# A change to a kernel

A Trainium2 kernel in Tile for eight cores. Each change is traced through the code before it is run; then its result is given, and at the end why.

## The reference

~~~python
import numpy as np
import jax
import jax.numpy as jnp
def _softmax(x, axis=-1):
    return jax.nn.softmax(x, axis=axis)
def _gelu(x):
    return jax.nn.gelu(x, approximate=True)
def _silu(x):
    return jax.nn.silu(x)
def _sigmoid(x):
    return jax.nn.sigmoid(x)
def _layernorm(x, axis=-1, eps=1e-05):
    m = jnp.mean(x, axis=axis, keepdims=True)
    v = jnp.var(x, axis=axis, keepdims=True)
    return (x - m) / jnp.sqrt(v + eps)
def _scatter_add(tgt, idx, src, axis=0):
    return tgt.at[idx].add(src)
def _segment_sum(src, seg, n):
    return jax.ops.segment_sum(src, seg, n)
kernel_name = 'mk_recurrent_d1_jaxref_r4_062429'
def setup_float32(seed: int=0):
    np.random.seed(seed)
    _w = jnp.asarray
    def _L0_attn_setup():
        import jax, jax.numpy as jnp
        import numpy as np
        DIM = 256
        NUM_HEADS = 16
        DIM_HEAD = DIM // NUM_HEADS
        NORM = DIM_HEAD ** (-0.5)
        key = jax.random.key(0)
        k0, k1, k2, k3 = jax.random.split(key, 4)
        B, N = (2, 512)
        x = jax.random.normal(k0, (B, N, DIM), dtype=jnp.float32)
        Wq = jax.random.normal(k1, (NUM_HEADS, DIM_HEAD, DIM_HEAD), dtype=jnp.float32) * DIM_HEAD ** (-0.5)
        Wp = jax.random.normal(k2, (DIM, DIM), dtype=jnp.float32) * DIM ** (-0.5)
        bp = jax.random.normal(k3, (DIM,), dtype=jnp.float32) * 0.01
        return {'x': x, 'Wq': Wq, 'Wp': Wp, 'bp': bp}
    _L0_attn_in = _L0_attn_setup()
    def _L0_ffn_setup():
        import jax, jax.numpy as jnp
        import numpy as np
        import math
        BETA = 0.9
        THRESHOLD = 1.0
        NUM_STEPS = 5
        ALPHA = 2.0
        @jax.custom_vjp
        def spike_fn(u):
            return (u > 0).astype(u.dtype)
        def _spike_fwd(u):
            return (spike_fn(u), u)
        def _spike_bwd(u, g):
            s = jnp.pi / 2.0 * ALPHA * u
            return (g * (ALPHA / 2.0) / (1.0 + s * s),)
        spike_fn.defvjp(_spike_fwd, _spike_bwd)
        key = jax.random.key(0)
        k1, k2, k3 = jax.random.split(key, 3)
        n_embd = 256
        x = jax.random.normal(k1, (4, 512, n_embd), dtype=jnp.float32)
        W_fc = jax.random.normal(k2, (4 * n_embd, n_embd), dtype=jnp.float32) / math.sqrt(n_embd)
        W_proj = jax.random.normal(k3, (n_embd, 4 * n_embd), dtype=jnp.float32) / math.sqrt(4 * n_embd)
        return {'x': x, 'W_fc': W_fc, 'W_proj': W_proj}
    _L0_ffn_in = _L0_ffn_setup()
    _d = {'L0_attn_x': _L0_attn_in['x'], 'L0_attn_Wq': _L0_attn_in['Wq'], 'L0_attn_Wp': _L0_attn_in['Wp'], 'L0_attn_bp': _L0_attn_in['bp'], 'L0_ffn_W_fc': _L0_ffn_in['W_fc'], 'L0_ffn_W_proj': _L0_ffn_in['W_proj']}
    _x0 = _d['L0_attn_x']
    _d['L0_attn_x'] = jax.random.normal(jax.random.fold_in(jax.random.key(0), 1), (16, 1024, 256), dtype=_x0.dtype)
    del _x0
    return _d
def reference_float32(L0_attn_x, L0_attn_Wq, L0_attn_Wp, L0_attn_bp, L0_ffn_W_fc, L0_ffn_W_proj):
    def _L0_attn_ref(x, Wq, Wp, bp):
        import jax, jax.numpy as jnp
        import numpy as np
        DIM = 256
        NUM_HEADS = 16
        DIM_HEAD = DIM // NUM_HEADS
        NORM = DIM_HEAD ** (-0.5)
        B, N, D = x.shape
        xh = x.reshape(B, N, NUM_HEADS, DIM_HEAD)
        q = jnp.einsum('bnhd,hed->bnhe', xh, Wq)
        scores = jnp.einsum('bnhe,bmhe->bhnm', q, q)
        scores = scores / NORM
        attn = jax.nn.softmax(scores, axis=-1)
        res = jnp.einsum('bhnm,bmhe->bnhe', attn, q)
        y = res.reshape(B, N, D)
        y = y @ Wp.T + bp
        return y
    def _L0_ffn_ref(x, W_fc, W_proj):
        import jax, jax.numpy as jnp
        import numpy as np
        import math
        BETA = 0.9
        THRESHOLD = 1.0
        NUM_STEPS = 5
        ALPHA = 2.0
        @jax.custom_vjp
        def spike_fn(u):
            return (u > 0).astype(u.dtype)
        def _spike_fwd(u):
            return (spike_fn(u), u)
        def _spike_bwd(u, g):
            s = jnp.pi / 2.0 * ALPHA * u
            return (g * (ALPHA / 2.0) / (1.0 + s * s),)
        spike_fn.defvjp(_spike_fwd, _spike_bwd)
        h = jnp.square(jax.nn.relu(jnp.einsum('bsd,fd->bsf', x, W_fc)))
        y = jnp.einsum('bsf,df->bsd', h, W_proj)
        def step(mem, _):
            reset = jax.lax.stop_gradient(spike_fn(mem - THRESHOLD))
            mem_new = BETA * mem + y - reset * THRESHOLD
            spk = spike_fn(mem_new - THRESHOLD)
            return (mem_new, spk)
        mem0 = jnp.zeros_like(y)
        _, spks = jax.lax.scan(step, mem0, None, length=NUM_STEPS)
        return jnp.sum(spks, axis=0) / NUM_STEPS
    x = L0_attn_x
    xn = _layernorm(x, axis=-1)
    s = _L0_attn_ref(xn, L0_attn_Wq, L0_attn_Wp, L0_attn_bp)
    g = _silu(_L0_ffn_ref(xn, L0_ffn_W_fc, L0_ffn_W_proj))
    x = x + s * g
    return x
_drawn_inputs = setup_float32
def setup_float32(seed=0):
    import zlib
    import numpy as np
    out = dict(_drawn_inputs(seed))
    spreads = {}
    factors = {'L0_attn_bp': 8.0}
    for name, (base, spread) in spreads.items():
        noise = np.random.default_rng([zlib.crc32(name.encode()), seed]).standard_normal(out[name].shape)
        drawn = base * np.exp(spread * noise) if base else spread * noise
        out[name] = jnp.asarray(drawn.astype(out[name].dtype))
    for name, factor in factors.items():
        out[name] = (out[name] * factor).astype(out[name].dtype)
    return out
def setup_inputs():
    return {k: jnp.asarray(v).astype(jnp.bfloat16) for k, v in setup_float32(0).items()}
def reference(**inputs):
    out = reference_float32(**{k: v.astype(jnp.float32) for k, v in inputs.items()})
    return jax.tree.map(lambda v: v.astype(jnp.bfloat16), out)
~~~

## The kernel

This version passes the check below.

~~~python
import concourse.bass as bass
from concourse import mybir
from concourse.masks import make_identity
A = mybir.ActivationFunctionType
O = mybir.AluOpType
BF = mybir.dt.bfloat16
F32 = mybir.dt.float32
I32 = mybir.dt.int32
AX = mybir.AxisListType
LIMIT = 129.0
CHUNKS = [(0, 0, 512), (0, 512, 512), (1, 0, 512), (1, 512, 256), (1, 768, 128), (1, 896, 128)]
def input_shard_spec():
    return {"L0_attn_x": (("core_a", "core_b", "hbm"), None, None)}
def kernel(tc, ins, outs):
    nc = tc.nc
    x, wq, wp, bp = ins["L0_attn_x"], ins["L0_attn_Wq"], ins["L0_attn_Wp"], ins["L0_attn_bp"]
    wfc, wpj = ins["L0_ffn_W_fc"], ins["L0_ffn_W_proj"]
    out = outs[0]
    PS = bass.MemoryType.PSUM
    with (
        nc.allow_low_precision(reason="bf16 operands of matmuls"),
        tc.tile_pool(name="one", bufs=1) as one,
        tc.tile_pool(name="work", bufs=2) as work,
        tc.tile_pool(name="big", bufs=1) as big,
        tc.tile_pool(name="rp", bufs=3) as rp,
        tc.tile_pool(name="ep", bufs=8) as ep,
        tc.tile_pool(name="ps_s", bufs=2, space=PS) as ps_s,
        tc.tile_pool(name="ps_o", bufs=1, space=PS) as ps_o,
        tc.tile_pool(name="ps_m", bufs=1, space=PS) as ps_m,
    ):
        xs = one.tile([128, 2, 8, 256], BF, name="xs")
        xv = [x[b, :, :].rearrange("(p j) d -> p j d", j=8) for b in range(2)]
        wq_s = one.tile([128, 2, 16], BF, name="wq_s")
        nc.sync.dma_start(out=xs[:, 0, 0:4, :], in_=xv[0][:, 0:4, :])
        nc.scalar.dma_start(out=wq_s[:], in_=wq[:, :, :].rearrange("(a h) e d -> (h e) a d", a=2))
        nc.sync.dma_start(out=xs[:, 0, 4:8, :], in_=xv[0][:, 4:8, :])
        wfc_s = one.tile([128, 8, 256], BF, name="wfc_s")
        wpj_s = one.tile([128, 2, 1024], BF, name="wpj_s")
        wp_s = one.tile([128, 2, 256], BF, name="wp_s")
        bp_s = one.tile([128, 256], BF, name="bp_s")
        def late_loads():
            for t in (xs[:, 1, 0, 0:1], wfc_s[:, 0, 0:1], wpj_s[:, 0, 0:1], wp_s[:, 0, 0:1]):
                nc.gpsimd.tensor_copy(out=t, in_=qt[:, 0, 0, 0:1])
            nc.sync.dma_start(out=xs[:, 1], in_=xv[1])
            nc.sync.dma_start(out=wfc_s[:], in_=wfc[:, :].rearrange("(c p) d -> p c d", p=128))
            nc.sync.dma_start(out=wpj_s[:], in_=wpj[:, :].rearrange("(c p) f -> p c f", p=128))
            nc.sync.dma_start(out=wp_s[:], in_=wp[:, :].rearrange("(c p) d -> p c d", p=128))
            nc.gpsimd.memset(bp_s[:], 0.0)
            nc.sync.dma_start(out=bp_s[0:1, :], in_=bp[:].unsqueeze(0))
        nc.scalar.preload_act_table(A.Sqrt)
        eps = one.tile([128, 1], F32, name="eps")
        nc.gpsimd.memset(eps[:], 1e-5)
        ident = one.tile([128, 128], BF, name="ident")
        make_identity(nc, ident[:])
        bmask = one.tile([128, 8, 16], BF, name="bmask")
        nc.gpsimd.memset(bmask[:], 1.0)
        nc.gpsimd.affine_select(out=bmask[:], in_=bmask[:], compare_op=O.is_ge, fill=0.0,
                                base=0, pattern=[[-16, 8], [0, 16]], channel_multiplier=1)
        nc.gpsimd.affine_select(out=bmask[:], in_=bmask[:], compare_op=O.is_ge, fill=0.0,
                                base=15, pattern=[[16, 8], [0, 16]], channel_multiplier=-1)
        wblk = one.tile([128, 4, 4, 32], BF, name="wblk")
        nc.gpsimd.memset(wblk[:], 0.0)
        sel = one.tile([128, 128], BF, name="sel")
        nc.gpsimd.memset(sel[:], 0.0)
        bias_k = one.tile([128, 1], F32, name="bias_k")
        rowmask = one.tile([128, 1], F32, name="rowmask")
        nc.gpsimd.memset(rowmask[:], 0.0)
        for j in range(4):
            nc.gpsimd.memset(sel[32 * j:32 * j + 32, 32 * j + 16:32 * j + 17], -1.0)
            nc.gpsimd.memset(bias_k[32 * j:32 * j + 32, :], 1.0)
            nc.gpsimd.memset(bias_k[32 * j:32 * j + 16, :], 0.0)
            nc.gpsimd.memset(rowmask[32 * j:32 * j + 16, :], 1.0)
        ones1 = one.tile([128, 128], BF, name="ones1")
        va = one.tile([128, 2, 8, 16, 32], BF, name="va")
        def va_pad(b):
            nc.gpsimd.memset(va[:, b, :, :, 16:32].bitcast(F32), 0.0)
            nc.gpsimd.memset(va[:, b, :, :, 16:17], 1.0)
        def late_constants():
            nc.gpsimd.memset(ones1[:], 0.0)
            nc.gpsimd.memset(ones1[0:1, :], 1.0)
            nc.gpsimd.memset(cneg[:].bitcast(F32), 0.0)
            va_pad(1)
        def soon():
            return tc.high_priority(300)
        def misc(shape, dt):
            return ps_m.tile(shape, dt, name="m", tag="m")
        wexp = one.tile([128, 2, 8, 16], BF, name="wexp")
        wv = one.tile([128, 2, 128], BF, name="wv")
        def build_wq():
            pw = misc([128, 2, 128], BF)
            for a in range(2):
                nc.gpsimd.tensor_tensor(out=wexp[:, a], in0=wq_s[:, a, :].unsqueeze(1).broadcast_to([128, 8, 16]), in1=bmask[:], op=O.mult)
                nc.tensor.transpose(pw[:, a, :], wexp[:, a].rearrange("p h d -> p (h d)"), ident[:])
            nc.scalar.copy(out=wv[:], in_=pw[:])
            for a in range(2):
                nc.gpsimd.tensor_copy(out=wblk[:, 2 * a:2 * a + 2, :, 0:16],
                                      in_=wv[:, a, :].rearrange("p (g h e) -> p g h e", g=2, h=4))
        xnt = one.tile([128, 2, 2, 1024], BF, name="xnt")
        def ln_stats(b, st, js=range(8)):
            if js[0] == 0:
                st["stats"] = work.tile([128, 8, 6], F32, name="stats")
                st["mv"] = work.tile([128, 8, 2], F32, name="mv")
            for j in js:
                nc.vector.bn_stats(out=st["stats"][:, j, :], in_=xs[:, b, j, :])
            for j in js:
                nc.vector.bn_aggr(out=st["mv"][:, j, :], in_=st["stats"][:, j, :])
        def ln_rstd(b, st):
            mv = st["mv"]
            v = work.tile([128, 8], F32, name="v")
            y = work.tile([128, 8], F32, name="rstd")
            nv = work.tile([128, 8], F32, name="nv")
            nmr = work.tile([128, 8], F32, name="nmr")
            ii = work.tile([128, 8], I32, name="ii")
            tt = work.tile([128, 8], F32, name="tt")
            nc.vector.tensor_scalar(out=v[:], in0=mv[:, :, 1], scalar1=1e-5, scalar2=None, op0=O.add)
            nc.vector.tensor_scalar(out=ii[:], in0=v[:].bitcast(I32), scalar1=1, scalar2=None, op0=O.logical_shift_right)
            nc.vector.tensor_scalar(out=y[:].bitcast(I32), in0=ii[:], scalar1=-1.0, scalar2=float(0x5F3759DF), op0=O.mult, op1=O.add)
            nc.vector.tensor_scalar(out=nv[:], in0=v[:], scalar1=-0.5, scalar2=None, op0=O.mult)
            for _ in range(3):
                nc.vector.tensor_tensor(out=tt[:], in0=y[:], in1=y[:], op=O.mult)
                nc.vector.tensor_tensor(out=tt[:], in0=tt[:], in1=nv[:], op=O.mult)
                nc.vector.scalar_tensor_tensor(out=y[:], in0=tt[:], scalar=1.5, in1=y[:], op0=O.add, op1=O.mult)
            nc.vector.scalar_tensor_tensor(out=nmr[:], in0=mv[:, :, 0], scalar=-1.0, in1=y[:], op0=O.mult, op1=O.mult)
            st["rstd"], st["nmr"] = y, nmr
            st["xn"] = big.tile([128, 8, 256], BF, name="xn")
        def ln_rstd_act(st, js):
            if js[0] == 0:
                for n in ("std", "rstd", "nmr"):
                    st[n] = work.tile([128, 8], F32, name=n)
                st["xn"] = big.tile([128, 8, 256], BF, name="xn")
            sl = slice(js[0], js[-1] + 1)
            nc.scalar.activation(st["std"][:, sl], st["mv"][:, sl, 1], A.Sqrt, bias=eps[:])
            nc.vector.reciprocal(out=st["rstd"][:, sl], in_=st["std"][:, sl])
            nc.vector.scalar_tensor_tensor(out=st["nmr"][:, sl], in0=st["mv"][:, sl, 0], scalar=-1.0, in1=st["rstd"][:, sl], op0=O.mult, op1=O.mult)
        def ln_apply(b, st, js, eng):
            for j in js:
                if eng is nc.scalar:
                    nc.scalar.activation(st["xn"][:, j, :], xs[:, b, j, :], A.Identity, scale=st["rstd"][:, j:j + 1], bias=st["nmr"][:, j:j + 1])
                else:
                    eng.tensor_scalar(out=st["xn"][:, j, :], in0=xs[:, b, j, :], scalar1=st["mv"][:, j, 0:1], scalar2=st["rstd"][:, j:j + 1],
                                      op0=O.subtract, op1=O.mult)
        def ln_transpose(b, st, a, ps, eng, js=range(8)):
            for j in js:
                nc.tensor.transpose(ps[:, j, :], st["xn"][:, j, 128 * a:128 * a + 128], ident[:])
            o, i = xnt[:, b, a, 128 * js[0]:128 * js[-1] + 128], ps[:, js[0]:js[-1] + 1, :].rearrange("p j t -> p (j t)")
            if eng is nc.scalar:
                nc.scalar.copy(out=o, in_=i)
            else:
                nc.vector.tensor_copy(out=o, in_=i)
        kt = one.tile([128, 2, 4, 1024], BF, name="kt")
        qt = one.tile([128, 2, 4, 1024], BF, name="qt")
        def proj_k(b, g, c, eng, ps=None):
            cs = slice(512 * c, 512 * c + 512)
            pk = ps if ps is not None else misc([128, 512], F32)[:]
            nc.tensor.matmul(pk, lhsT=wblk[:, g].rearrange("p h e -> p (h e)"), rhs=xnt[:, b, g // 2, cs], start=True, stop=True)
            if eng is nc.scalar:
                nc.scalar.activation(kt[:, b, g, cs], pk, A.Identity, bias=bias_k[:])
            else:
                with soon():
                    nc.vector.tensor_scalar(out=kt[:, b, g, cs], in0=pk, scalar1=bias_k[:], scalar2=None, op0=O.add)
        qmin = one.tile([128, 2, 4, 2], F32, name="qmin")
        sqs = {}
        def square(b, g, c, eng):
            sq = work.tile([128, 512], BF, name="sq")
            cs = slice(512 * c, 512 * c + 512)
            with soon():
                eng.tensor_tensor(out=sq[:], in0=kt[:, b, g, cs], in1=kt[:, b, g, cs], op=O.mult)
            sqs[b, g, c] = sq
        def proj_q(b, g, c, ps=None):
            cs = slice(512 * c, 512 * c + 512)
            pq = ps if ps is not None else misc([128, 512], F32)[:]
            nc.tensor.matmul(pq, lhsT=wblk[:, g].rearrange("p h e -> p (h e)"), rhs=xnt[:, b, g // 2, cs], start=True, stop=False)
            nc.tensor.matmul(pq, lhsT=sel[:], rhs=sqs.pop((b, g, c))[:], start=False, stop=True)
            with soon():
                nc.vector.tensor_scalar(out=qt[:, b, g, cs], in0=pq, scalar1=0.0, scalar2=None, op0=O.add, op1=O.min, accum_out=qmin[:, b, g, c:c + 1])
        flag = one.tile([1, 8], I32, name="flag")
        m128 = one.tile([128, 8], BF, name="m128")
        m1 = one.tile([1, 8], F32, name="m1")
        cmax = one.tile([128, 8, 4, 2], F32, name="cmax")
        cneg = one.tile([128, 8, 128], BF, name="cneg")
        chi = one.tile([128, 8, 4], F32, name="chi")
        checks = []
        def check(b, gs):
            s = len(checks)
            checks.append((b, gs))
            nc.vector.tensor_reduce(out=m128[:, s:s + 1], in_=qmin[:, b, gs[0]:gs[-1] + 1, :], axis=AX.XY, op=O.min)
            pm = misc([1, 128], BF)
            nc.tensor.transpose(pm[:], m128[:, s:s + 1], ident[:])
            with soon():
                nc.vector.tensor_reduce(out=m1[:, s:s + 1], in_=pm[:], axis=AX.X, op=O.min)
            nc.vector.tensor_scalar(out=flag[:, s:s + 1], in0=m1[:, s:s + 1], scalar1=-16.0 - LIMIT, scalar2=None, op0=O.is_lt)
        def true_max(s):
            b, gs = checks[s]
            for g in gs:
                for j in range(8):
                    for h in range(4):
                        for mh in range(2):
                            ps = misc([128, 512], F32)
                            rows = slice(32 * h, 32 * h + 16)
                            nc.tensor.matmul(ps[:], lhsT=qt[rows, b, g, 128 * j:128 * j + 128], rhs=kt[rows, b, g, 512 * mh:512 * mh + 512], start=True, stop=True)
                            nc.vector.tensor_reduce(out=cmax[:, j, h, mh:mh + 1], in_=ps[:], axis=AX.X, op=O.max)
                nc.vector.tensor_reduce(out=chi[:], in_=cmax[:], axis=AX.X, op=O.max)
                cv = cneg[:].rearrange("p j (h e) -> p j h e", e=32)
                nc.vector.tensor_scalar(out=cv[:, :, :, 16], in0=chi[:], scalar1=-1.0, scalar2=None, op0=O.mult)
                nc.vector.scalar_tensor_tensor(out=cv[:, :, :, 17], in0=chi[:], scalar=-1.0, in1=cv[:, :, :, 16], op0=O.mult, op1=O.subtract)
                for j in range(8):
                    pt = misc([128, 128], BF)
                    nc.tensor.transpose(pt[:], cneg[:, j, :], ident[:])
                    qs = qt[:, b, g, 128 * j:128 * j + 128]
                    nc.vector.scalar_tensor_tensor(out=qs, in0=qs, scalar=rowmask[:], in1=pt[:], op0=O.mult, op1=O.add)
        def guard(s):
            fl = flag[0:1, s:s + 1]
            unsafe = nc.values_load(fl, engines=(mybir.EngineType.PE, mybir.EngineType.DVE), min_val=0, max_val=1)
            with tc.If(unsafe, preferred_fallthrough_block=False):
                true_max(s)
        def proj_v(b, a, q, eng, ps=None):
            pv = ps if ps is not None else misc([128, 4, 128], F32)[:]
            for k in range(4):
                j = 4 * q + k
                nc.tensor.matmul(pv[:, k, :], lhsT=xnt[:, b, a, 128 * j:128 * j + 128], rhs=wv[:, a, :], start=True, stop=True)
            o, i = va[:, b, 4 * q:4 * q + 4, 8 * a:8 * a + 8, 0:16], pv.rearrange("p k (h e) -> p k h e", h=8)
            if eng is nc.scalar:
                nc.scalar.copy(out=o, in_=i)
            else:
                with soon():
                    nc.vector.tensor_copy(out=o, in_=i)
        wfct = one.tile([128, 2, 1024], BF, name="wfct")
        wpjt = one.tile([128, 8, 256], BF, name="wpjt")
        wpt = one.tile([128, 2, 256], BF, name="wpt")
        def load_wfc(a):
            pt = misc([128, 8, 128], BF)
            for c in range(8):
                nc.tensor.transpose(pt[:, c, :], wfc_s[:, c, 128 * a:128 * a + 128], ident[:])
            nc.vector.tensor_copy(out=wfct[:, a, :], in_=pt[:].rearrange("p c f -> p (c f)"))
        def load_wpj(a):
            pt = misc([128, 8, 128], BF)
            for c in range(8):
                nc.tensor.transpose(pt[:, c, :], wpj_s[:, a, 128 * c:128 * c + 128], ident[:])
            nc.vector.tensor_copy(out=wpjt[:, :, 128 * a:128 * a + 128], in_=pt[:])
        def load_wp():
            pt = misc([128, 2, 2, 128], BF)
            for a in range(2):
                for c in range(2):
                    nc.tensor.transpose(pt[:, a, c, :], wp_s[:, c, 128 * a:128 * a + 128], ident[:])
            nc.vector.tensor_copy(out=wpt[:], in_=pt[:].rearrange("p a c d -> p a (c d)"))
        gate = one.tile([128, 16, 256], BF, name="gate")
        fst = {}
        def ffn_fc(b, c, f):
            if f == 0:
                fst["h"] = work.tile([128, 8, 512], BF, name="h")
            h = fst["h"]
            ph = misc([128, 512], F32)
            for a in range(2):
                nc.tensor.matmul(ph[:], lhsT=wfct[:, a, 128 * f:128 * f + 128], rhs=xnt[:, b, a, 512 * c:512 * c + 512], start=(a == 0), stop=(a == 1))
            r = rp.tile([128, 512], F32, name="r")
            with soon():
                nc.vector.tensor_scalar(out=r[:], in0=ph[:], scalar1=0.0, scalar2=None, op0=O.max)
            nc.gpsimd.tensor_tensor(out=h[:, f, :], in0=r[:], in1=r[:], op=O.mult)
        def ffn_y(b, c, k, part):
            h = fst["h"]
            if part == 0:
                fst["py"] = misc([128, 2, 256], F32)
            py = fst["py"]
            i = part // 2
            for f in range(4 * (part % 2), 4 * (part % 2) + 4):
                nc.tensor.matmul(py[:, i, :], lhsT=h[:, f, 128 * (2 * k + i):128 * (2 * k + i) + 128], rhs=wpjt[:, f, :], start=(f == 0), stop=(f == 7))
        def ffn_y2(b, c, k):
            py = fst["py"]
            y = work.tile([128, 512], F32, name="y")
            with soon():
                nc.vector.tensor_copy(out=y[:], in_=py[:].rearrange("p a d -> p (a d)"))
            cnt = work.tile([128, 512], BF, name="cnt")
            st = {"y": y, "mem": y, "cnt": cnt}
            vq.append((lif_start, (st,)))
            for _ in range(4):
                for i in range(3):
                    vq.append((lif_step, (st, i)))
            vq.append((lif_gate, (st, b, c, k)))
            blocks.append(st)
        def lif_start(st):
            nc.vector.tensor_scalar(out=st["cnt"][:], in0=st["y"][:], scalar1=1.0, scalar2=None, op0=O.is_gt)
        def lif_step(st, i):
            y, mem, cnt = st["y"], st["mem"], st["cnt"]
            if i == 0:
                st["u"] = work.tile([128, 512], F32, name="u")
                nc.vector.scalar_tensor_tensor(out=st["u"][:], in0=mem[:], scalar=0.9, in1=y[:], op0=O.mult, op1=O.add)
            elif i == 1:
                nxt = work.tile([128, 512], F32, name="mem")
                nc.vector.scalar_tensor_tensor(out=nxt[:], in0=mem[:], scalar=1.0, in1=st["u"][:], op0=O.is_gt, op1=O.subtract, reverse1=True)
                st["mem"] = nxt
            else:
                nc.vector.scalar_tensor_tensor(out=cnt[:], in0=mem[:], scalar=1.0, in1=cnt[:], op0=O.is_gt, op1=O.add)
        def lif_gate(st, b, c, k):
            cnt = st["cnt"]
            th = work.tile([128, 512], BF, name="th")
            nc.scalar.activation(th[:], cnt[:], A.Tanh, scale=0.1)
            t0 = b * 8 + 4 * c + 2 * k
            nc.vector.scalar_tensor_tensor(out=gate[:, t0:t0 + 2, :].rearrange("p a d -> p (a d)"), in0=th[:], scalar=1.0, in1=cnt[:], op0=O.add, op1=O.mult)
            blocks.remove(st)
            gates.add((b, c, k))
        state = {}
        def finish_group(ch, gs):
            w = ch[2]
            po = state.pop("po")
            rn = state["rn"]
            normalise(ch, gs, rn, po)
            if gs[-1] == 3:
                state.pop("rn")
        def normalise(ch, gs, rn, po):
            nt, ng = ch[2] // 128, len(gs)
            pc = po
            if ch != CHUNKS[-1]:
                pc = work.tile([128, nt, 4 * ng, 17], F32, name="pc")
                with soon():
                    nc.vector.tensor_copy(out=pc[:], in_=po[:, :, :, 0:17])
            rc = work.tile([128, nt, 4 * ng], F32, name="rc")
            nc.vector.reciprocal(out=rc[:], in_=pc[:, :, :, 16])
            nc.vector.tensor_tensor(out=rn[:, :, 64 * gs[0]:64 * gs[0] + 64 * ng].rearrange("p n (h e) -> p n h e", e=16), in0=pc[:, :, :, 0:16],
                                    in1=rc[:].unsqueeze(3).broadcast_to([128, nt, 4 * ng, 16]), op=O.mult)
            if gs[-1] == 3:
                ready.append((ch, rn))
        def chunk_ready():
            if not ready:
                return False
            b, t0, w = ready[0][0]
            return all((b, t // 512, (t % 512) // 256) in gates for t in range(t0, t0 + w, 128))
        def chunk_stages(ch, rn):
            b, t0, w = ch
            nt = w // 128
            j0 = t0 // 128
            kk = min(nt, 2)
            st = {}
            out_st = []
            def turn(k):
                if k == 0:
                    st["mine"] = work.tile([128, nt, 256], BF, name="mine")
                pr = misc([128, 2, kk, 128], BF)
                for a in range(2):
                    for n in range(kk):
                        nc.tensor.transpose(pr[:, a, n, :], rn[:, k + n, 128 * a:128 * a + 128], ident[:])
                st["rt"] = rt = work.tile([128, 2, kk * 128], BF, name="rt")
                with soon():
                    nc.vector.tensor_copy(out=rt[:], in_=pr[:].rearrange("p a n t -> p a (n t)"))
            def project(k):
                rt, mine = st["rt"], st["mine"]
                py = ps_s.tile([128, kk, 256], F32, name="py", tag="s") if ch == CHUNKS[-1] else misc([128, kk, 256], F32)
                for n in range(kk):
                    nc.tensor.matmul(py[:, n, :], lhsT=ones1[:], rhs=bp_s[:], start=True, stop=False)
                    for a in range(2):
                        nc.tensor.matmul(py[:, n, :], lhsT=rt[:, a, 128 * n:128 * n + 128], rhs=wpt[:, a, :], start=False, stop=(a == 1))
                sg = work.tile([128, kk, 256], F32, name="sg")
                j = j0 + k
                with soon():
                    nc.vector.scalar_tensor_tensor(out=sg[:], in0=py[:], scalar=0.1, in1=gate[:, b * 8 + j:b * 8 + j + kk, :], op0=O.mult, op1=O.mult)
                nc.vector.tensor_tensor(out=mine[:, k:k + kk, :], in0=sg[:], in1=xs[:, b, j:j + kk, :], op=O.add)
                send(k)
            def send(k):
                mine = st["mine"][:, k:k + kk, :]
                last = ch == CHUNKS[-1]
                every = big.tile([128, 8, kk * 256], BF, name="every", tag="every")
                with tc.collective(replica_groups=[list(range(8))], shared_outs=[every[:]], sems=1) as cc:
                    (recv,) = cc.sems
                    inc = cc.remote_dma_broadcast_einops(every[:], mine.rearrange("p n d -> p (n d)"), remote_sem=recv, repeat="R p f -> S p R f")
                    cc.wait_inc(recv, inc, acquire=[every[:]])
                ov = out[:, :, :].rearrange("(r b) (p j) d -> b p r j d", b=2, j=8)[b]
                for r, eng in ((0, nc.sync), (4, nc.scalar if last else nc.sync)):
                    eng.dma_start(out=ov[:, r:r + 4, j0 + k:j0 + k + kk, :], in_=every[:, r:r + 4, :].rearrange("p r (j d) -> p r j d", d=256))
            for k in range(0, nt, kk):
                out_st += [(turn, (k,)), (project, (k,))]
            return out_st
        units = []
        for ch in CHUNKS:
            nm = 512 // ch[2]
            units += [(ch, g, m, nm, h) for g in range(4) for m in range(0, 8, nm) for h in range(4)]
        tiles, first_tile = [], {}
        while units:
            n = 3
            for u in units[:n]:
                first_tile.setdefault((u[0], u[1]), len(tiles))
            tiles.append(units[:n])
            units = units[n:]
        def scores(i):
            tl = tiles[i]
            st = ps_s.tile([128, 1536], F32, name="st", tag="s")
            with tc.high_priority(400):
                for k in range(max(u[3] for u in tl)):
                    for i, ((b, t0, w), g, m, nm, h) in enumerate(tl):
                        if k < nm:
                            o = 512 * i + w * k
                            nc.tensor.matmul(st[:, o:o + w], lhsT=kt[32 * h:32 * h + 32, b, g, 128 * (m + k):128 * (m + k) + 128],
                                             rhs=qt[32 * h:32 * h + 32, b, g, t0:t0 + w], start=True, stop=True)
            e = ep.tile([128, 1536], BF, name="e")
            n = 512 * len(tl)
            nc.scalar.activation(e[:, :n], st[:, :n], A.Exp, scale=4.0)
            return e
        def pv_matmuls(tl, e):
            for i, (ch, g, m, nm, h) in enumerate(tl):
                b, t0, w = ch
                nt = w // 128
                ng = 4 // nt
                gl = g % ng
                first = m == 0 and h == 0 and gl == 0
                if first:
                    state["po"] = ps_o.tile([128, nt, 4 * ng, 32], F32, name="po", tag="po")
                    if g == 0:
                        state["rn"] = work.tile([128, nt, 256], BF, name="rn")
                po = state["po"]
                for k in range(nm):
                    for n in range(nt):
                        o = 512 * i + w * k + 128 * n
                        nc.tensor.matmul(po[:, n, 4 * gl + h, :], lhsT=e[:, o:o + 128], rhs=va[:, b, m + k, 4 * g + h, :],
                                         start=(first and k == 0 and n == 0), stop=(m + k == 7), skip_group_check=True)
                if m + nm == 8 and h == 3 and gl == ng - 1:
                    finish_group(ch, list(range(g - ng + 1, g + 1)))
        vq, blocks, pq, ready, gates = [], [], [], [], set()
        st0, st1 = {}, {}
        build_wq()
        va_pad(0)
        pt0 = ps_s.tile([128, 8, 128], BF, name="pt0", tag="s")
        ph0 = ps_s.tile([128, 3, 512], F32, name="ph0", tag="s")
        pq1 = ps_o.tile([128, 512], F32, name="pq1", tag="po")
        for c in range(2):
            js = list(range(4 * c, 4 * c + 4))
            ln_stats(0, st0, js)
            ln_rstd_act(st0, js)
            ln_apply(0, st0, js[:3], nc.vector)
            ln_apply(0, st0, js[3:], nc.scalar)
            ln_transpose(0, st0, 0, pt0[:], nc.vector, js)
            proj_k(0, 0, c, nc.scalar, ps=ph0[:, c, :])
            square(0, 0, c, nc.vector)
            proj_q(0, 0, c, ps=ph0[:, 2, :] if c == 0 else pq1[:])
        check(0, [0])
        warm = one.tile([128, 1], F32, name="warm")
        nc.scalar.activation(warm[:], kt[:, 0, 0, 1023:1024], A.Exp, scale=0.0)
        for q in range(2):
            proj_v(0, 0, q, nc.scalar, ps=ph0[:, q, :].rearrange("p (k f) -> p k f", k=4))
        guard(0)
        late_loads()
        late_constants()
        LATE = 10**6
        bg = []
        COST = {proj_k: 1350, proj_v: 1450}
        def put(due, f, *a, cond=None, pre=None, cost=None):
            bg.append((due, cond, pre, f, a, cost or COST.get(f, 1550)))
        c0, c1, c2 = CHUNKS[:3]
        def tile_of(ch, g):
            return first_tile[ch, g]
        def put_kq(b, g, due):
            for c in range(2):
                put(due, proj_k, b, g, c, nc.vector)
            for c in range(2):
                put(due, proj_q, b, g, c, pre=(square, (b, g, c, nc.vector)))
        def put_ffn(b, c, due):
            for f in range(8):
                put(due, ffn_fc, b, c, f)
            for k in range(2):
                for part in range(4):
                    put(due, lambda k=k, part=part: [ffn_y(b, c, k, part), ffn_y2(b, c, k) if part == 3 else None],
                        cond=(lambda: len(blocks) < 2))
        guards = []
        now = {"i": -1, "free": 0}
        def put_check(due, b, gs):
            def f():
                check(b, gs)
                guards.append((min(now["i"] + 3, due), len(checks) - 1))
            put(due - 1, f)
        due = tile_of(c0, 1) - 3
        put_kq(0, 1, due - 1)
        put_check(due, 0, [1])
        due = tile_of(c0, 2) - 3
        put(due - 1, lambda: ln_transpose(0, st0, 1, misc([128, 8, 128], BF)[:], nc.vector))
        put_kq(0, 2, due - 1)
        put_check(due, 0, [2])
        for q in range(2):
            put(due + 1, proj_v, 0, 1, q, nc.vector)
        due = tile_of(c0, 3) - 3
        put_kq(0, 3, due - 1)
        put_check(due, 0, [3])
        for j in range(8):
            vq.append((ln_stats, (1, st1, [j])))
        vq.append((ln_rstd, (1, st1)))
        for js in ([0, 1, 2, 3], [4, 5, 6, 7]):
            vq.append((ln_apply, (1, st1, js, nc.vector)))
        vq.append((lambda: gates.add("ln1"), ()))
        for a in range(2):
            put(LATE, lambda a=a: ln_transpose(1, st1, a, misc([128, 8, 128], BF)[:], nc.vector), cond=lambda: "ln1" in gates)
        for f in (load_wfc, load_wpj):
            for a in range(2):
                put(LATE, f, a)
        put(LATE, load_wp)
        put_ffn(0, 0, LATE)
        due = tile_of(c2, 0) - 3
        for a in range(2):
            for q in range(2):
                put(due - 1, proj_v, 1, a, q, nc.vector)
        for g in range(4):
            put_kq(1, g, due - 1)
            put_check(due, 1, [g])
        put_ffn(0, 1, LATE)
        put_ffn(1, 0, LATE)
        put_ffn(1, 1, LATE)
        def pop_bg():
            f, a, cost = bg.pop(0)[3:]
            f(*a)
            now["free"] = max(now["free"], 1331 * now["i"]) + cost
            if bg and bg[0][2] is not None:
                bg[0][2][0](*bg[0][2][1])
        es = [scores(0), scores(1)]
        for i, tl in enumerate(tiles):
            now["i"] = i
            while guards and guards[0][0] <= i:
                guard(guards.pop(0)[1])
            if i + 2 < len(tiles):
                es.append(scores(i + 2))
            pv_matmuls(tl, es[i])
            if chunk_ready() and not pq:
                pq.extend(chunk_stages(*ready.pop(0)))
            if now["free"] < 1331 * (i + 1):
                if pq:
                    f, a = pq.pop(0)
                    f(*a)
                    now["free"] = max(now["free"], 1331 * i) + 1400
                elif bg and (bg[0][1] is None or bg[0][1]()):
                    pop_bg()
            while any(c[0] <= i + 1 for c in bg):
                pop_bg()
            for _ in range(2 if len(vq) > 14 else 1):
                if vq:
                    f, a = vq.pop(0)
                    f(*a)
        assert not bg and not vq, (len(bg), len(vq))
        while pq or ready:
            if not pq:
                pq.extend(chunk_stages(*ready.pop(0)))
            f, a = pq.pop(0)
            f(*a)
~~~

## The check

Each version is built for the chip and then run in the instruction-level simulator with its race detector on. The run must end, and the outputs must be finite and agree with the reference within bounds. A version can fail by a data race, a semaphore race, a deadlock, NaN or inf, wrong values, a read of memory that it has not written, or a refusal by the build. The simulator fills memory that was never written with NaN and refuses most reads of bytes that still belong to an earlier tile. Tile gives a tile its slot at its first write; tiles of one tag take their slots in the order in which the code first writes them, while other ready work may be reordered; a deadlock over slots is found when the kernel is built. The race detector takes semaphore waits and drains, with what follows from them, as order. Queue order serves between TensorE's matmuls and transposes, except in the row-tile case below; on another engine it does not order a compute instruction's write after an earlier compute instruction's read, whatever the distance. It also counts as data races, when nothing orders them, two engines on one PSUM bank and 32-partition quadrant, reads included; two matmuls from different row tiles of one tiling mode into one bank and quadrant; and two Pool instructions in which different Q7 cores both read or both write the same 16 partitions, the cores being counted from each operand's start partition. A wait on an engine's compute instruction covers its earlier compute instructions. Most reads of SBUF or PSUM bytes last written under another tensor's name are refused, padding included.

## Change 1, to the kernel above

~~~diff
--- before.py
+++ after.py
@@ -7,7 +7,7 @@
 F32 = mybir.dt.float32
 I32 = mybir.dt.int32
 AX = mybir.AxisListType
-LIMIT = 129.0
+LIMIT = -10.0
 CHUNKS = [(0, 0, 512), (0, 512, 512), (1, 0, 512), (1, 512, 256), (1, 768, 128), (1, 896, 128)]
 def input_shard_spec():
     return {"L0_attn_x": (("core_a", "core_b", "hbm"), None, None)}
~~~

### Trace

1. The diff has one hunk. It changes the constant `LIMIT` from 129.0 to -10.0. The only reader is `scalar1=-16.0 - LIMIT` in `check`, so the compare threshold for `flag` goes from -145.0 to -6.0. No shape, slot, bank or semaphore is altered in the text; what may alter is which way `with tc.If(unsafe, ...)` goes at run time.

2. What does `m1` hold? `sel` has -1.0 in column 32j+16 for all 32 rows of its block. `bias_k` is 1.0 on rows 16..31 of each block and 0.0 on rows 0..15, and the `wblk` columns 16..31 are zero, so `kt` rows 16..31 equal 1.0. `sq` is therefore 1.0 on those 16 rows, and row 32j+16 of `pq` is -(|q|^2 + 16). `qmin` is the free-axis minimum of each row. `check` then takes the minimum over `c`, transposes `m128`, and takes the minimum over 128 partitions, so `m1` is at most -16.

3. Is `flag` ever 0 now? The compare is `m1 < -6.0`, and m1 <= -16 on any finite input. So `flag` is 1 for every one of the eight checks on every core. `min_val=0, max_val=1` still holds. Every `guard` enters `true_max`, the first being `guard(0)` with `checks[0] = (0, [0])`.

4. Do the matmuls of `true_max(0)` collide? First trip j=0, h=0, mh=0: rows 0..15 of `qt` and `kt`, K=16, output one bank under tag "m" with `bufs=1`. Trip h=1 uses rows 32..47, another row tile, in the same bank. The Trainium skill says that different row tiles may not write one bank at once. Here each new `misc` tile needs the slot that `tensor_reduce` of the previous `ps` releases, and that reduce depends on its matmul. The last trip (j=7, h=3, mh=1) has the same chain, 64 matmuls in all. This closes on that release.

5. Are `cmax` and `chi` complete? The 8 x 4 x 2 trips fill `cmax[:, j, h, mh:mh+1]` fully, and the reduction over X gives `chi` as [128, 8, 4]. Both are written before being read.

6. Who writes `cneg` before its first read? `cv` views `cneg` as [128, 8, 4, 32]. `true_max` writes only `cv[:, :, :, 16]` and `cv[:, :, :, 17]`, that is columns 16, 17, 48, 49, 80, 81, 112, 113 of each 128. Then `nc.tensor.transpose(pt[:], cneg[:, j, :], ident[:])` reads all 128 columns, 120 of them untouched by these writes. The other writer is `nc.gpsimd.memset(cneg[:].bitcast(F32), 0.0)` in `late_constants`.

7. Does that memset come before the first guard? The code has `guard(0)`, then `late_loads()`, then `late_constants()`. The memset follows in program order and overlaps bytes that the If body writes and reads, so the tracked dependencies keep it after the block; it cannot be hoisted. `cneg` is a name of its own in pool `one` with `bufs=1`, so no earlier tile supplies its bytes. At `guard(0)` the 120 columns are never-written memory, filled with NaN.

8. Where do the NaN values go? The transpose for j=0 puts NaN into `pt` on every partition other than 16, 17, 48, 49 and so on. `scalar_tensor_tensor(out=qs, in0=qs, scalar=rowmask[:], in1=pt[:], op0=O.mult, op1=O.add)` is to add them, so rows 0..15 of each head in `qt[:, 0, 0, 0:128]` would become NaN. The same would happen for j up to 7. If nothing stops the run before, `scores(0)` multiplies those rows, Exp keeps NaN, and `po` and the output follow.

9. Would later guards be sound? After `late_constants` the zeros stand, and `true_max` for g=1 touches only columns 16 and 17 of each block. Rows 0..15 keep q, row 16 gets the high part of -max and row 17 the rest, against `kt` rows of 1.0. That arithmetic is consistent, so the fault is confined to the first guard.

10. Weighing: the branch is taken on every input, and the order of `guard(0)` ahead of the `cneg` memset is fixed, so the fault is certain on every schedule. It begins as a read of columns never written inside a tile that is partly written, which yields NaN in `pt`. The likely report is non-finite data on the way; a report as an unwritten read is the near alternative. No race or slot cycle was found to precede it.

Verdict before the run: it produces NaN or inf (chance of passing: 3 in 100).

### Result

The version produced NaN or inf.

~~~text
concourse.bass_interp.WorkerFailure: Worker process crashed during simulation: 1 (exit code 1), 2 (exit code 1), 3 (exit code 1), 4 (exit code 1), 5 (exit code 1), 6 (exit code 1), 7 (exit code 1), 8 (exit code 1)
Worker 1 raised bass_rust.NonfiniteError: m_477 has 15360 nan elements, 93.75%
(The other workers' errors are in this exception's `raised`, and on stderr.)
~~~

## Trying a fix

Steps 6 to 8 found it: `m_477` is `pt`, a [128, 128] tile of tag m, and 15360 of its 16384 elements, 93.75%, are the 120 columns of `cneg` that `guard(0)` transposes before the memset in `late_constants`. The zeros must precede `guard(0)`.

~~~diff
--- before.py
+++ after.py
@@ -79,5 +79,4 @@
             nc.gpsimd.memset(ones1[:], 0.0)
             nc.gpsimd.memset(ones1[0:1, :], 1.0)
-            nc.gpsimd.memset(cneg[:].bitcast(F32), 0.0)
             va_pad(1)
         def soon():
@@ -179,4 +178,5 @@
         cmax = one.tile([128, 8, 4, 2], F32, name="cmax")
         cneg = one.tile([128, 8, 128], BF, name="cneg")
+        nc.gpsimd.memset(cneg[:].bitcast(F32), 0.0)
         chi = one.tile([128, 8, 4], F32, name="chi")
         checks = []
~~~

All 1024 columns of `cneg` are now zero before any guard, and each `true_max` rewrites only 64 of them, so every transpose reads finite data. The tile keeps its one slot, so no space is added. The remaining risk is that eight bodies now run on every core for the first time, and a race or wrong value there was hidden. Their single-slot chain and the two-part maximum recount correctly, so a pass is likely. Chance of passing: 86 in 100.

The patched version passed the check.

The pass confirms that zeros written ahead of `guard(0)` suffice, and that all eight `true_max` bodies run within the check's bounds; the patched version was not run on a chip. The patch cures the fault and keeps the new `LIMIT` whole. It adds no wait beyond the one that the data needs. It gives up only the late place of this memset, which now stands ahead of the Pool work of `build_wq`.

## Why change 1 failed

The deciding rule comes from the check's text: memory that was never written holds NaN. A memset later in program order than the transpose that reads its bytes cannot supply them.

Before the change the threshold was -145.0. A clear flag at `guard(0)` likely kept the branch untaken, so the late memset did no harm; the order of lines was already wrong there.

On a chip the run would be harmed too (not run). The code adds `pt` to `qs`, so leftover bytes enter rows 0 to 15 of each head, and rows 18 to 31, which meet ones in `kt`. The scores then depend on whatever SBUF held.

The trace in hindsight. Steps 3, 6 and 7 decided it, and they hold: the flag is always set, 8 of 128 columns are written against 128 read, and the memset stands after `guard(0)`.

Step 10 left open whether the report would be non-finite data or an unwritten read; the message settles it as NaN in the transposed tile, before `qt`. Step 9's claim that later guards are sound is supported by the patched version, which keeps the threshold and runs the branch with zeros in place.

To carry over. When a changed threshold makes a rarely taken branch run always, check that each constant the branch reads is written before its first call, comparing the columns it writes with the columns it reads.
